# A change to a kernel

A Trainium2 kernel in raw Bass. Each change is traced through the code before it is run; then its result is given, and at the end why.

## The inputs

The reference program's inputs, by name, type and shape:

~~~text
x: float32 [16, 64, 512]
ctx_4096: float32 [16, 64, 512]
mask_BxSxS2_ff0: float32 [16, 64, 64]
g_xattn: float32 [2]
g_ffn: float32 [2]
L0_xattn_Wq: float32 [64, 64]
L0_xattn_bq: float32 [64]
L0_xattn_Wk: float32 [64, 64]
L0_xattn_bk: float32 [64]
L0_xattn_Wv: float32 [64, 64]
L0_xattn_bv: float32 [64]
L0_xattn_Wo: float32 [64, 64]
L0_xattn_bo: float32 [64]
L0_ffn_W_base: float32 [512, 512]
L0_ffn_b_base: float32 [512]
L0_ffn_W_router: float32 [8, 512]
L0_ffn_lora_A: float32 [8, 16, 512]
L0_ffn_lora_B: float32 [8, 512, 16]
L1_xattn_wq: float32 [512, 4096]
L1_xattn_wk: float32 [512, 1024]
L1_xattn_wv: float32 [512, 1024]
L1_xattn_wo: float32 [4096, 512]
L1_ffn_gate_qweight: int32 [64, 1376]
L1_ffn_gate_scales: float32 [4, 1376]
L1_ffn_gate_qzeros: int32 [4, 172]
L1_ffn_gate_g_idx: int32 [512]
L1_ffn_up_qweight: int32 [64, 1376]
L1_ffn_up_scales: float32 [4, 1376]
L1_ffn_up_qzeros: int32 [4, 172]
L1_ffn_up_g_idx: int32 [512]
L1_ffn_down_qweight: int32 [172, 512]
L1_ffn_down_scales: float32 [10, 512]
L1_ffn_down_qzeros: int32 [10, 64]
L1_ffn_down_g_idx: int32 [1376]
~~~

## The kernel

This version passes the check below. Parts that the changes do not touch are left out, as marked.

~~~python
from contextlib import ExitStack
import numpy as np
import concourse.bass as bass
from concourse import mybir
F32 = mybir.dt.float32
F32R = mybir.dt.float32r
I32 = mybir.dt.int32
U32 = mybir.dt.uint32
BF16 = mybir.dt.bfloat16
ALU = mybir.AluOpType
ACT = mybir.ActivationFunctionType
AX = mybir.AxisListType
P = 128
B, C, D = 16, 64, 512
TOK = B * C
NT = TOK // P
BT = P // C
DC = D // P
HALF = 512
NHALF = TOK // HALF
TPH = HALF // P
# ... lines 22 to 25 left out
BH = BT * LH
WG = P // BH
GW = 4
NE, RANK = 8, 16
# ... lines 30 to 35 stand in the diff
MATS = (("gate", D, INTER, GK), ("up", D, INTER, GK), ("down", INTER, D, GD))
ROW0 = (0, D, 2 * D)
COL0 = (0, INTER, 2 * INTER)
def inner(t):
    return min(P, INTER - P * t)
def carve(buf, *parts):
    views, at = {}, 0
    for name, length in parts:
        views[name] = buf[:, at:at + length]
        at += length
    assert at <= buf.shape[1]
    return views
def build_program(nc, a, out):
    with ExitStack() as top:
        def sbuf(ctx, name, shape, dt=F32):
            return ctx.enter_context(nc.sbuf_tensor(name, shape, dt))
        ps = top.enter_context(nc.psum_tensor("ps", [P, 8, 512], F32))
        x = sbuf(top, "x", [P, NT, D])
        ident = sbuf(top, "ident", [P, P])
# ... lines 55 to 61 left out
        g["piece_landed"] = [top.enter_context(nc.semaphore(f"piece_landed{i}")) for i in range(2)]
# ... lines 63 to 70 left out
        g["idx_landed"] = [top.enter_context(nc.semaphore(f"idx_landed{i}")) for i in range(2)]
        for name in ("high_ready", "low_ready", "lora_landed", "cleared", "scales_landed", "scales_step", "rest_ready", "parts_ready",
                     "rows_ready"):
            g[name] = top.enter_context(nc.semaphore(name))
        g["onehot"] = sbuf(top, "onehot", [P, 2 * D + INTER], BF16)
        g["rows"] = sbuf(top, "rows", [P, 2 * INTER + D], BF16)
# ... lines 77 to 87 stand in the diff
            g["wb_raw"] = views["wb_raw"].rearrange("p (c n) -> p c n", c=DC)
            g["la_raw"] = views["la_raw"].rearrange("p (c n) -> p c n", c=DC)
            for name in ("lb", "bb", "srow", "rest"):
                g[name] = views[name]
            g["gi"] = [views[name].bitcast(I32) for name in ("gi", "srow")]
            g["zq"] = [views[name].bitcast(I32) for name in ("zq0", "zq1")]
# ... lines 94 to 101 left out
        with ExitStack() as last:
            for name in ("xh", "xl"):
                g[name] = sbuf(last, name + "4", [P, DC, TOK], F32R)
            g["h"] = sbuf(last, "h", [P, NTI, TOK])
            g["wd"] = sbuf(last, "wd", [P, NTI, D])
            for name, cols in (("hh", TOK), ("hl", TOK), ("wdh", D), ("wdl", D)):
# ... lines 108 to 156 stand in the diff
    stats, mv, veps, rstd, mhalf = g["stats"], g["mv"], g["veps"], g["rstd"], g["mhalf"]
    with ExitStack() as ctx:
        def sb(name, shape, dt=F32):
            return ctx.enter_context(nc.sbuf_tensor(name, shape, dt))
        def sem(name):
            return ctx.enter_context(nc.semaphore(name))
        ctxt = sb("ctxt", [P, NT, D])
        w4 = sb("w4", [P, 4, P])
        bias = sb("bias", [P, 4])
# ... lines 166 to 170 left out
        xn = sb("xn", [P, 2, D])
# ... lines 172 to 176 left out
        mx = sb("mx", [P, D // P, BH])
        att = sb("att", [P, D // P, WIN, BH])
        sm = sb("sm", [P, D // P, BH])
        rs = sb("rs", [P, D // P, BH])
# ... lines 181 to 205 left out
        shifted = sem("shifted")
        exp_ready = sem("exp_ready")
# ... lines 208 to 218 left out
        S = [ps[:, 0, :], ps[:, 1, :]]
# ... lines 220 to 235 left out
        def _(sp):
# ... lines 237 to 239 left out
            sp.dma_start(w4[:, :, :], a["W4"].rearrange("p (j c) -> p j c", j=4)).then_inc(w4_landed, 16)
            sp.dma_start(ctxt[:, 0, :], cr[0:P, :]).then_inc(ctx_landed[0], 16)
# ... lines 242 to 248 stand in the diff
            for m in range(3):
                load_scales(sp, a, g, m)
            load_groups(sp, a, g, 1)
        @block.gpsimd
        def _(pool):
# ... lines 254 to 265 left out
            for s in range(NT + 1):
# ... lines 267 to 276 left out
                if s >= 1:
                    i = s - 1
                    for w in range(0, WIN // 2, 2):
# ... lines 280 to 282 left out
                        pool.tensor_tensor(r2[:, w:w + 2, :], r[:, w:w + 2, :], r[:, WIN // 2 + w:WIN // 2 + w + 2, :],
                                           ALU.add).then_inc(rsum_ready, 1)
            row_scales(pool, g, st)
        @block.scalar
        def _(act):
            act.dma_start(bias[:, :], a["bias"]).then_inc(small_landed, 16)
            act.dma_start(graw[:, :], a["gates"].partition_broadcast(P)).then_inc(small_landed, 16)
            act.dma_start(sel[:, :, :], a["sel"].rearrange("p (a b) -> p a b", a=2)).then_inc(tables_landed, 16)
            act.dma_start(ident[:, :], a["ident"]).then_inc(tables_landed, 16)
# ... lines 292 to 295 left out
            act.activation(gbo[:, :], bias[:, 3:4], ACT.Copy, scale=gate[:, 0:1]).then_inc(gate_ready, 1)
            act.wait_ge(pad_zeroed, 2)
            def project(i):
                act.wait_ge(qkv_done, 3 * i + 1)
                if i >= 2:
                    act.wait_ge(prod_ready, (PARTS - 1) * (i - 1))
                    act.wait_ge(last_prod_ready, i - 1)
                act.activation(q[:, i % 2, :], M, ACT.Identity, bias=bias[:, 0:1]).then_inc(qkv_ready, 1)
                act.wait_ge(qkv_done, 3 * i + 2)
                act.activation(kpad[:, i % 2, PAD_L:PAD_L + D], RING[0], ACT.Identity, bias=bias[:, 1:2])\
                   .then_inc(qkv_ready, 1)
                act.wait_ge(qkv_done, 3 * i + 3)
                if i >= 3:
                    act.wait_ge(r_ready, WIN * (i - 2))
                act.activation(vpad[:, i % 3, PAD_L:PAD_L + D], RING[1], ACT.Identity, bias=bias[:, 2:3])\
                   .then_inc(qkv_ready, 1)
            def output(i):
# ... lines 313 to 315 left out
                act.activation(o[:, :], M, ACT.Identity, bias=gbo[:, 0:1], scale=gate[:, 0:1]).then_inc(o_ready, 1)
# ... lines 317 to 413 left out
        def _(pe):
            pe.wait_ge(w4_landed, 16)
            def project(i):
                pe.wait_ge(xn_ready, i + 1)
                if i >= 3:
                    pe.wait_ge(o_ready, i - 2)
                pe.matmul(M, w4[:, 0, :], xn[:, i % 2, :], start=True, stop=True).then_inc(qkv_done, 1)
                pe.wait_ge(ctx_landed[i], 16)
                if i >= 3:
                    pe.wait_ge(r_ready, WIN * (i - 2))
                for j in (1, 2):
                    pe.matmul(RING[j - 1], w4[:, j, :], ctxt[:, i, :], start=True, stop=True).then_inc(qkv_done, 1)
            def reduce_heads(i, part):
# ... lines 427 to 432 left out
                for u in (2 * part, 2 * part + 1):
                    dst = S[u // 4][32 * (u % 4):32 * (u % 4) + 32, :]
# ... lines 435 to 506 left out
        last = dve.bn_aggr(g["mv"][:, i, :], g["stats"][:, i, :])
# ... lines 508 to 523 left out
        last = pe.transpose(g["ps"][:, banks[i % len(banks)], c * P:(c + 1) * P], xn[:, i % 2, c * P:(c + 1) * P], g["ident"][:, :])
# ... lines 525 to 548 left out
def three_passes(pe, dst, lhs, rhs, chunks, first=True, final=True):
    for c in range(chunks):
        (lh, ll), (rh, rl) = lhs(c), rhs(c)
        pe.matmul(dst, lh, rh, start=(first and c == 0), stop=False)
        pe.matmul(dst, lh, rl, start=False, stop=False)
        last = pe.matmul(dst, ll, rh, start=False, stop=(final and c == chunks - 1))
    return last
def lora_loads(sp, a, g):
    er = NE * RANK
    landed = g["lora_landed"]
# ... lines 559 to 575 left out
def scales_scalar(act, g, m, k):
    ncols = MATS[m][2]
    rows, rest, cols = g["rows"], g["rest"], slice(COL0[m], COL0[m] + ncols)
# ... lines 579 to 588 left out
def scales_pool(pool, g, m, k):
    ncols = MATS[m][2]
    cols = slice(COL0[m], COL0[m] + ncols)
    before = (g["srow"] if k == 0 else g["rest"])[0:96, 0:ncols]
    pool.wait_ge(g["scales_step"], 3 * m + (1 if k == 0 else 3))
    pool.tensor_tensor(g["rest"][0:96, 0:ncols], before, g["rows"][0:96, cols], ALU.subtract).then_inc(g["rest_ready"], 1)
def load_groups(sp, a, g, m):
    name, k, ncols, groups = MATS[m]
    landed = g["idx_landed"][m % 2]
# ... lines 598 to 605 left out
def routed_lora(nc, a, g):
    ps, x, ident, gate = g["ps"], g["x"], g["ident"], g["gate"]
    ER = NE * RANK
    with ExitStack() as ctx:
        def sb(name, shape, dt=F32):
            return ctx.enter_context(nc.sbuf_tensor(name, shape, dt))
        def sem(name):
            return ctx.enter_context(nc.semaphore("b_" + name))
        xn = sb("b_xn", [P, 2, D])
# ... lines 615 to 665 left out
        def _(sp):
            cT = a["ctxT"].rearrange("(c p) t -> p c t", p=P)
            for u in range(DC * NHALF):
                c, h = u % DC, u // DC
                if u >= 2:
                    sp.wait_ge(cl_ready, u - 1)
                if u == 2:
# ... lines 673 to 678 stand in the diff
            pool.wait_ge(g["lora_landed"], 16 * LORA_LOADS)
            pool.wait_ge(wh_ready, 1)
            pool.tensor_tensor(lal[:, :, :], la_raw[:, :, :], lah[:, :, :].bitcast(F32), ALU.subtract).then_inc(wl_ready, 1)
            pool.wait_ge(wh_ready, 2)
            pool.tensor_tensor(wbl[:, :, :], wb_raw[:, :, :], wbh[:, :, :].bitcast(F32), ALU.subtract).then_inc(wl_ready, 1)
            pool.wait_ge(gb_ready, 1)
            for i in range(NT):
                pool.wait_ge(n["xn_ready"], i + 1)
                pool.tensor_tensor(x[:, i, :], x[:, i, :], gb[:, :], ALU.add).then_inc(xb_ready, 1)
            for u in range(DC * NHALF):
                c, h = u % DC, u // DC
# ... lines 690 to 696 stand in the diff
        def _(act):
            act.wait_ge(g["lora_landed"], 16 * LORA_LOADS)
            act.activation(lah[:, :, :], la_raw[:, :, :], ACT.Copy).then_inc(wh_ready, 1)
            norm_scalar(act, g, n, XT)
            act.activation(wbh[:, :, :], wb_raw[:, :, :], ACT.Copy).then_inc(wh_ready, 1)
            act.activation(gb[:, :], bb[:, :], ACT.Copy, scale=gate[:, 2:3]).then_inc(gb_ready, 1)
            for h in range(NHALF):
                act.wait_ge(small_done, h + 1)
                act.activation(lgT[:, h * HALF:(h + 1) * HALF], ps[0:NE, SMALL[h], :], ACT.Copy).then_inc(small_ready, 1)
            for h in range(NHALF):
                act.wait_ge(small_done, NHALF + h + 1)
                act.activation(hT[:, h * HALF:(h + 1) * HALF], ps[:, SMALL[h], :], ACT.Copy).then_inc(small_ready, 1)
            act.wait_ge(diff_ready, 1)
            act.activation(e2[:, :], dl[:, :], ACT.Exp).then_inc(e2_ready, 1)
            for u in range(DC * NHALF):
# ... lines 712 to 718 stand in the diff
            norm_vector(dve, g, n, xn, XT)
            chain = [0]
# ... lines 721 to 747 left out
                    dve.tensor_scalar(g["rows"][z, COL0[m]:COL0[m] + ncols], gi[z, 0:ncols], 1.0, None, ALU.add)\
# ... lines 749 to 760 left out
            dve.tensor_tensor(dl[:, :], top8[:, :, 1], top8[:, :, 0], ALU.subtract).then_inc(diff_ready, 1)
# ... lines 762 to 780 left out
            dve.wait_ge(small_ready, 2 * NHALF)
# ... lines 782 to 802 left out
        def _(pe):
            norm_tensor(pe, g, n, xn, XT)
            pe.wait_ge(wl_ready, 1)
            def small(part, h):
                cols = slice(ER, ER + NE) if part == 0 else slice(0, ER)
                t = slice(h * HALF, (h + 1) * HALF)
                if part == 0:
                    pe.wait_ge(n["xl_ready"], TPH * (h + 1))
                else:
                    pe.wait_ge(small_ready, h + 1)
                three_passes(pe, ps[0:cols.stop - cols.start, SMALL[h], :], lambda c: (lah[:, c, cols], lal[:, c, cols]),
                             lambda c: (g["xh"][:, c, t], g["xl"][:, c, t]), DC).then_inc(small_done, 1)
# ... lines 815 to 817 left out
            pe.wait_ge(small_ready, NHALF)
# ... lines 819 to 828 left out
            def experts(i):
# ... lines 830 to 832 left out
                pe.transpose(ps[:, WX, 0:P], wx[:, i % 2, :], ident[:, :]).then_inc(wxT_done, 1)
# ... lines 834 to 841 left out
                experts(i)
def rotary_attention(nc, a, g):
# ... lines 844 to 866 stand in the diff
        def sb(name, shape, dt=F32):
            return ctx.enter_context(nc.sbuf_tensor(name, shape, dt))
        def sem(name):
            return ctx.enter_context(nc.semaphore("c_" + name))
        ch, cl = g["ch"], g["cl"]
        cs = sb("cs", [P, 2, C])
        woh = g["woh"] = sb("woh", [P, 2, GRP, D], F32R)
# ... lines 874 to 895 stand in the diff
        vproj_done = sem("vproj_done")
        vT_ready = sem("vT_ready")
        vtr_done = sem("vtr_done")
# ... lines 899 to 910 stand in the diff
        oh_ready, ol_ready = sem("oh_ready"), sem("ol_ready")
# ... lines 912 to 937 stand in the diff
                r = NROT * sl + p
                h = sl % NHALF
# ... lines 940 to 955 stand in the diff
                    due = piece_due(c, last)
# ... lines 957 to 966 stand in the diff
            with pool.Fori(0, PAIRS - 1) as b:
                steps(b, False)
            steps(PAIRS - 1, True)
            row_scales(pool, g, st)
# ... lines 971 to 980 stand in the diff
            def values_out(b, sl):
# ... lines 982 to 1014 stand in the diff
                if due:
                    piece, db, odd = due
# ... lines 1017 to 1024 stand in the diff
            for i in range(TPH, NT):
                norm_high(act, g, n, XT, i)
            values(0, 0)
            high_piece(act, g, 0, 0, O01)
            high_piece(act, g, 0, 0, O23)
# ... lines 1030 to 1037 left out
        def _(dve):
            def rotary(b, sl, p):
                r = NROT * sl + p
                count = NROT * SLOTS2 * b + r
                bank = ps[:, PROJ[BANK_OF[p]], :].rearrange("p (b t) -> p b t", t=C)
                dve.wait_ge(proj_done, count + 1)
                if r >= 2:
                    dve.wait_ge(rope_ready, count - 1)
                A = ra[:, r % 2, :].rearrange("p (b t) -> p b t", t=C)
                R_ = rb[:, r % 2, :].rearrange("p (b t) -> p b t", t=C)
                nb = HALF // C
                hd = DK // 2
                dve.tensor_tensor(A, bank, cs[:, 0, :].unsqueeze(1).broadcast_to([P, nb, C]), ALU.mult)
# ... lines 1051 to 1096 stand in the diff
                dve.scalar_tensor_tensor(x[:, i, :], ps[:, WO[c % 2], :], gate[:, 1:2], x[:, i, :], ALU.mult, ALU.add)\
                   .then_inc(x_ready, 1)
# ... lines 1099 to 1101 left out
            def step(b, c, last=False):
                sl, j = c // TPH, c % TPH
                early = last and c >= STEPS2 - TPH
                if tile_exists(c - 3, last) and not (last and c > STEPS2 - TPH):
                    low_out(b, c - 3)
# ... lines 1107 to 1132 stand in the diff
            for p in range(1, NROT):
# ... lines 1134 to 1140 stand in the diff
                for c in BODY:
                    step(b, c)
            for c in BODY:
                step(PAIRS - 1, c, last=True)
            row_variances(dve, g, st)
        @block.tensor
# ... lines 1147 to 1170 stand in the diff
                last.then_inc(proj_done, 1)
            def project_v(b, sl):
# ... lines 1173 to 1221 stand in the diff
                three_passes(pe, ps[:, WO[c % 2], :],
                             lambda h: (oh[:, c % 2, h * P:(h + 1) * P], ol[:, c % 2, h * P:(h + 1) * P]),
                             lambda h: (woh[:, head % 2, h, :], wol[:, head % 2, h, :]), GRP).then_inc(wo_done, 1)
# ... lines 1225 to 1244 stand in the diff
            norm_turn(pe, g, n, xn, XT, 0)
            norm_turn(pe, g, n, xn, XT, 1)
            norm_turn(pe, g, n, xn, XT, 2)
            norm_turn(pe, g, n, xn, XT, 3)
            project_v(0, 0)
            norm_turn(pe, g, n, xn, XT, 4)
            norm_turn(pe, g, n, xn, XT, 5)
            pe.wait_ge(n["xl_ready"], TPH)
# ... lines 1253 to 1268 left out
def load_unit(sp, a, g, u):
# ... lines 1270 to 1276 left out
    if m < 2:
        for c in range(DC):
            src = bass.AP(q.tensor, q.offset + rows_packed * c * ncols + P * t, [[ncols, rows_packed], [0, PACK], [1, w]])
            sp.dma_start(g["qraw"][:, u % 2, c * P:c * P + w], src).then_inc(g["q_landed"][u % 2], 16)
    else:
        src = bass.AP(q.tensor, q.offset + rows_packed * t * ncols, [[ncols, w // PACK], [0, PACK], [1, ncols]])
        sp.dma_start(g["qraw"][0:w, u % 2, :], src).then_inc(g["q_landed"][u % 2], 16)
def gate_up(nc, a, g):
    ps, x, ident, gate, h, wd = g["ps"], g["x"], g["ident"], g["gate"], g["h"], g["wd"]
    onehot, rows = g["onehot"], g["rows"]
    with ExitStack() as ctx:
        def sb(name, shape, dt=F32):
            return ctx.enter_context(nc.sbuf_tensor(name, shape, dt))
        def sem(name):
            return ctx.enter_context(nc.semaphore("d_" + name))
        xn = sb("d_xn", [P, 2, D])
# ... lines 1293 to 1308 left out
        Z, SC = (0, 1), (2, 3)
# ... lines 1310 to 1318 left out
        def landed(u):
# ... lines 1320 to 1361 left out
        def _(dve):
# ... lines 1363 to 1367 left out
            def unpack(u):
# ... lines 1369 to 1375 left out
                if m == 2:
                    dst = wd[0:inner(t), t, :]
                else:
                    if t >= 1:
                        dve.wait_ge(wl_ready, 2 * (t - 1) + m + 1)
                    dst = unit_view(wf[:, m, :], t, m)
# ... lines 1382 to 1407 left out
        def _(pe):
            def zeros_and_scales(u):
# ... lines 1410 to 1412 left out
                pieces = [(ROW0[m] + c * P, P, COL0[m] + t * P, c * P, inner(t)) for c in range(DC)]
                if m == 2:
                    pieces = [(ROW0[m] + t * P, inner(t), COL0[m], 0, D)]
# ... lines 1416 to 1466 left out
def down(nc, a, g, out):
    ps, x, gate, h, wd = g["ps"], g["x"], g["gate"], g["h"], g["wd"]
    with ExitStack() as ctx:
        def sb(name, shape, dt=F32):
            return ctx.enter_context(nc.sbuf_tensor(name, shape, dt))
        def sem(name):
            return ctx.enter_context(nc.semaphore("e_" + name))
# ... lines 1474 to 1482 left out
        def _(sp):
            rows = out.rearrange("b s d -> (b s) d")
# ... lines 1485 to 1507 left out
        def _(pe):
            for t in range(NTI):
# ... lines 1510 to 1512 left out
                for i in range(NT):
                    tok = slice(i * P, (i + 1) * P)
                    last = three_passes(pe, ps[:, i, :], lambda c: (hh[0:w, t % 2, tok], hl[0:w, t % 2, tok]),
                                        lambda c: (wdh[0:w, t % 2, :], wdl[0:w, t % 2, :]), 1,
                                        first=(t == 0), final=(t == NTI - 1))
# ... lines 1518 to 1568 left out
        for part in ("qweight", "scales", "qzeros", "g_idx"):
# ... lines 1570 to 1580 left out
~~~

## The check

Each version is built for the chip and then run in the instruction-level simulator with its race detector on. The run must end, and the outputs must be finite and agree with the reference within bounds. A version can fail by a data race, a semaphore race, a deadlock, NaN or inf, wrong values, a read of memory that it has not written, or a refusal by the build. The simulator fills memory that was never written with NaN and refuses most reads of bytes that still belong to an earlier tile. The race detector takes semaphore waits and drains, with what follows from them, as order. Queue order serves between TensorE's matmuls and transposes, except in the row-tile case below; on another engine it does not order a compute instruction's write after an earlier compute instruction's read, whatever the distance. It also counts as data races, when nothing orders them, two engines on one PSUM bank and 32-partition quadrant, reads included; two matmuls from different row tiles of one tiling mode into one bank and quadrant; and two Pool instructions in which different Q7 cores both read or both write the same 16 partitions, the cores being counted from each operand's start partition. A wait on an engine's compute instruction covers its earlier compute instructions. Most reads of SBUF or PSUM bytes last written under another tensor's name are refused, padding included.

## Change 1, to the kernel above

~~~diff
--- before.py
+++ after.py
@@ -30,6 +30,7 @@
 LORA_SCALE = 32.0 / 16.0
 NQ, NKV, DK = 32, 8, 128
 GRP = NQ // NKV
+PIECES = 6
 INTER, PACK, BITS = 1376, 8, 4
 NTI = -(-INTER // P)
 GK, GD = D // 128, INTER // 128
@@ -77,11 +78,10 @@
         with ExitStack() as first:
             g["stage"] = sbuf(first, "stage", [P, 2, 2 * D])
             shared = sbuf(first, "shared", [P, 8 * TOK])
-            views = carve(shared, ("qT", GRP * TOK), ("kT", TOK), ("vT", HALF), ("mask", NT * C), ("ra", 2 * HALF), ("rb", 2 * HALF))
-            g["qT"] = views["qT"].rearrange("p (h t) -> p h t", h=GRP)
+            views = carve(shared, ("qT", GRP * TOK), ("kT", TOK), ("vT", HALF), ("ra", 2 * HALF), ("rb", 2 * HALF))
+            g["qT"] = views["qT"].rearrange("p (i b h t) -> p i b h t", i=NT, b=BT, h=GRP)
             g["kT"] = views["kT"]
             g["vT"] = views["vT"]
-            g["mask"] = views["mask"].rearrange("p (i k) -> p i k", i=NT)
             g["ra"], g["rb"] = (views[name].rearrange("p (b t) -> p b t", b=2) for name in ("ra", "rb"))
             views = carve(shared, ("wb_raw", DC * D), ("la_raw", DC * (NE * RANK + NE)), ("lb", D), ("bb", D), ("gi", INTER),
                           ("srow", INTER), ("rest", INTER), ("zq0", INTER // PACK), ("zq1", INTER // PACK))
@@ -108,49 +108,45 @@
                 g[name] = sbuf(last, name, [P, 2, cols], F32R)
             gate_up(nc, a, g)
             down(nc, a, g, out)
-KV, Q01, Q23, O01, O23 = range(5)
+WK, Q01, Q23, WV, O01, O23 = range(PIECES)
 def piece_number(pair, odd, piece):
-    return 10 * pair + 5 * odd + piece
-def stage_view(g, odd, piece):
-    buf = g["stage"][:, (5 * odd + piece) % 2, :]
-    if piece == KV:
-        return buf.rearrange("p (j c n) -> p j c n", j=2, c=DC)
+    return PIECES * (2 * pair + odd) + piece
+def stage_view(g, piece):
+    buf = g["stage"][:, piece % 2, :]
+    if piece in (WK, WV):
+        return buf[:, 0:DC * DK].rearrange("p (c n) -> p c n", c=DC)
     if piece in (Q01, Q23):
         return buf.rearrange("p (c n) -> p c n", c=DC)
     return buf.rearrange("p (h n) -> p h n", h=2)
 def piece_view(g, odd, piece, part):
-    if piece == KV:
-        return g["wkv" + part][:, :, :, :]
+    if piece in (WK, WV):
+        return g["wkv" + part][:, 0 if piece == WK else 1, :, :]
     if piece in (Q01, Q23):
-        half = piece - Q01
+        half = 0 if piece == Q01 else 1
         return g["wq" + part][:, :, half * 2 * DK:(half + 1) * 2 * DK]
     half = piece - O01
     return g["wo" + part][:, odd, 2 * half:2 * half + 2, :]
 def load_piece(sp, a, g, pair, odd, piece, first=False):
     if not first:
         sp.wait_ge(g["low_ready"], piece_number(pair, odd, piece) - 1)
-    dst = stage_view(g, odd, piece)
-    landed = g["piece_landed"][(5 * odd + piece) % 2]
+    dst = stage_view(g, piece)
+    landed = g["piece_landed"][piece % 2]
     kv, w = 2 * pair + odd, 2 * DK
-    if piece == KV:
-        for j, name in enumerate(("wk", "wv")):
-            src = a[name].rearrange("(c p) n -> p c n", p=P)[:, :, bass.ds(kv * DK, DK)]
-            sp.dma_start(dst[:, j, :, :], src).then_inc(landed, 16)
+    if piece in (WK, WV):
+        src = a["wk" if piece == WK else "wv"].rearrange("(c p) n -> p c n", p=P)[:, :, bass.ds(kv * DK, DK)]
     elif piece in (Q01, Q23):
-        src = a["wq"].rearrange("(c p) n -> p c n", p=P)[:, :, bass.ds((2 * kv + piece - Q01) * w, w)]
-        sp.dma_start(dst, src).then_inc(landed, 16)
+        src = a["wq"].rearrange("(c p) n -> p c n", p=P)[:, :, bass.ds((2 * kv + (0 if piece == Q01 else 1)) * w, w)]
     else:
         src = a["wo"][bass.ds((2 * kv + piece - O01) * w, w), :].rearrange("(h p) n -> p h n", p=P)
-        sp.dma_start(dst, src).then_inc(landed, 16)
+    sp.dma_start(dst, src).then_inc(landed, 16)
 def landed_count(pair, odd, piece):
-    n = 5 * odd + piece
-    return 96 * pair + 16 * sum(2 if k % 5 == KV else 1 for k in range(n % 2, n + 1, 2))
+    return 16 * (PIECES // 2 * (2 * pair + odd) + piece // 2 + 1)
 def high_piece(act, g, pair, odd, piece):
-    act.wait_ge(g["piece_landed"][(5 * odd + piece) % 2], landed_count(pair, odd, piece))
-    act.activation(piece_view(g, odd, piece, "h"), stage_view(g, odd, piece), ACT.Copy).then_inc(g["high_ready"], 1)
+    act.wait_ge(g["piece_landed"][piece % 2], landed_count(pair, odd, piece))
+    act.activation(piece_view(g, odd, piece, "h"), stage_view(g, piece), ACT.Copy).then_inc(g["high_ready"], 1)
 def low_piece(pool, g, pair, odd, piece):
     pool.wait_ge(g["high_ready"], piece_number(pair, odd, piece) + 1)
-    pool.tensor_tensor(piece_view(g, odd, piece, "l"), stage_view(g, odd, piece),
+    pool.tensor_tensor(piece_view(g, odd, piece, "l"), stage_view(g, piece),
                        piece_view(g, odd, piece, "h").bitcast(F32), ALU.subtract).then_inc(g["low_ready"], 1)
 def windowed_attention(nc, a, g):
     ps, x, ident, gate = g["ps"], g["x"], g["ident"], g["gate"]
@@ -242,7 +238,7 @@
             for i in range(1, NT):
                 sp.dma_start(x[:, i, :], xr[i * P:(i + 1) * P, :]).then_inc(x_landed[i], 16)
                 sp.dma_start(ctxt[:, i, :], cr[i * P:(i + 1) * P, :]).then_inc(ctx_landed[i], 16)
-            load_piece(sp, a, g, 0, 0, KV, first=True)
+            load_piece(sp, a, g, 0, 0, WK, first=True)
             load_piece(sp, a, g, 0, 0, Q01, first=True)
             lora_loads(sp, a, g)
             load_groups(sp, a, g, 0)
@@ -673,6 +669,7 @@
                     load_groups(sp, a, g, 2)
                 sp.dma_start(c_raw[:, u % 2, :], cT[:, c, h * HALF:(h + 1) * HALF]).then_inc(c_landed[u % 2], 16)
             load_piece(sp, a, g, 0, 0, Q23)
+            load_piece(sp, a, g, 0, 0, WV)
             load_piece(sp, a, g, 0, 0, O01)
         @block.gpsimd
         def _(pool):
@@ -690,7 +687,7 @@
                 t = slice(h * HALF, (h + 1) * HALF)
                 pool.wait_ge(ch_ready, u + 1)
                 pool.tensor_tensor(cl[:, c, t], c_raw[:, u % 2, :], ch[:, c, t].bitcast(F32), ALU.subtract).then_inc(cl_ready, 1)
-            for piece in (KV, Q01, Q23):
+            for piece in (WK, Q01, Q23, WV):
                 low_piece(pool, g, 0, 0, piece)
             row_scales(pool, g, st)
         @block.scalar
@@ -712,7 +709,7 @@
                 c, h = u % DC, u // DC
                 act.wait_ge(c_landed[u % 2], 16 * (u // 2 + 1))
                 act.activation(ch[:, c, h * HALF:(h + 1) * HALF], c_raw[:, u % 2, :], ACT.Copy).then_inc(ch_ready, 1)
-            for piece in (KV, Q01, Q23):
+            for piece in (WK, Q01, Q23, WV):
                 high_piece(act, g, 0, 0, piece)
         @block.vector
         def _(dve):
@@ -844,23 +841,27 @@
     ps, x, ident, gate = g["ps"], g["x"], g["ident"], g["gate"]
     wqh, wql, wkvh, wkvl = g["wqh"], g["wql"], g["wkvh"], g["wkvl"]
     SCALE = float(np.float32(1.0) / np.sqrt(np.float32(DK)))
-    SLOTS = NKV * NHALF
-    STEPS = SLOTS * TPH
     NROT = 1 + GRP
-    PIECE_OF = {(0, 1): KV, (0, 2): Q01, (1, 0): Q23, (1, 1): O01, (1, 2): O23}
+    HP = GRP // 2
+    GROUPS = HP * BT
+    PACK2 = 2 * C
+    KEYS = GROUPS * C
     PAIRS, SLOTS2, STEPS2 = NKV // 2, 2 * NHALF, 2 * NHALF * TPH
     HEAD = 5
     BODY = range(HEAD, HEAD + STEPS2)
+    PIECE_AT = {1: WK, 2: Q01, 3: Q23, 4: WV, 5: O01, 6: O23}
+    ROTARY_OF = {0: (0, 1), 1: (2, 3), 2: (4,), 3: ()}
+    BANK_OF = (0, 1, 0, 1, 0)
     def projecting(c, last):
         return not (last and c // TPH + 1 >= SLOTS2)
     def tile_exists(c, last):
         return c >= 0 and not (last and c >= STEPS2)
     def piece_due(c, last):
-        sl = c // TPH
-        if last and sl // NHALF + 1 >= 2:
+        nxt = c // NT + 1
+        piece = PIECE_AT.get(c % NT)
+        if piece is None or (last and nxt >= 2):
             return None
-        piece = PIECE_OF.get((sl % NHALF, c % TPH))
-        return None if piece is None else (piece, (sl // NHALF + 1) // 2, (sl // NHALF + 1) % 2)
+        return piece, nxt // 2, nxt % 2
     def step_number(b, c):
         return STEPS2 * b + c
     with ExitStack() as ctx:
@@ -874,22 +875,21 @@
         wol = g["wol"] = sb("wol", [P, 2, GRP, D], F32R)
         vh = sb("vh", [P, NT, DK], F32R)
         vl = sb("vl", [P, NT, DK], F32R)
-        s = sb("s", [P, 2, GRP, C])
-        mx = sb("c_mx", [P, GRP])
-        sm = sb("c_sm", [P, GRP])
-        rs = sb("c_rs", [P, 2, GRP])
-        bd = sb("bd", [P, 2, GRP, P])
-        ah = sb("ah", [P, GRP * P], F32R)
-        al = sb("al", [P, GRP * P], F32R)
+        mask = sb("mask", [P, NT, BT * C])
+        xn = sb("c_xn", [P, 2, D])
+        s, pr = (xn[:, j, :].rearrange("p (b k) -> p b k", b=2) for j in range(2))
+        mn = sb("c_mn", [P, 2, GROUPS])
+        sm = sb("c_sm", [P, 2, GROUPS])
+        rs = sb("c_rs", [P, 2, GROUPS])
+        ah = sb("ah", [P, KEYS], F32R)
+        al = sb("al", [P, KEYS], F32R)
         oh = sb("oh", [P, 2, GRP * P], F32R)
         ol = sb("ol", [P, 2, GRP * P], F32R)
-        xn = bd[:, :, :, :].rearrange("p b h k -> p b (h k)")
         n = norm_sems(sem, "n")
         st = stat_sems(sem)
         low_ready = g["low_ready"]
-        qT, kT, vT, mask, ra, rb = (g[name] for name in ("qT", "kT", "vT", "mask", "ra", "rb"))
+        qT, kT, vT, ra, rb = (g[name] for name in ("qT", "kT", "vT", "ra", "rb"))
         loaded = sem("loaded")
-        bd_zeroed = sem("bd_zeroed")
         proj_done = sem("proj_done")
         rope_a = sem("rope_a")
         rope_ready = sem("rope_ready")
@@ -899,12 +899,10 @@
         vh_ready, vl_ready = sem("vh_ready"), sem("vl_ready")
         sc_done = sem("sc_done")
         masked = sem("masked")
-        max_ready = sem("max_ready")
-        shifted = sem("shifted")
+        min_ready = sem("min_ready")
         exp_ready = sem("exp_ready")
-        sum_ready = sem("sum_ready")
         rs_ready = sem("rs_ready")
-        bd_ready = sem("bd_ready")
+        pr_ready = sem("pr_ready")
         aT_done = sem("aT_done")
         ah_ready, al_ready = sem("ah_ready"), sem("al_ready")
         pv_done = sem("pv_done")
@@ -912,26 +910,36 @@
         wo_done = sem("wo_done")
         x_ready = sem("x_ready")
         PROJ = (0, 1)
-        SCB = (2, 3)
-        TR, PV, WO = 4, 5, (6, 7)
+        SC, TR, PV, WO = 2, 3, (4, 5), (6, 7)
         XT = (2, 3, 6, 7)
+        def half_of(bank, c):
+            at = (c % 2) * KEYS
+            return ps[:, bank, at:at + KEYS]
+        def weighted_sum(c):
+            at = (c % 2) * KEYS
+            return ps[:, PV[0]:PV[1] + 1, at:at + KEYS].rearrange("p k (h q) -> p k h q", h=GRP)
+        def by_batch(buf, c):
+            return buf[:, c % 2, :].rearrange("p (h k q) -> p k h q", h=GRP, k=BT)
+        def value_banks(b, sl):
+            return (PV[0], PV[1]) if sl == 0 and isinstance(b, int) and b == 0 else (PROJ[1], PROJ[1])
         block = ctx.enter_context(nc.Block())
         @block.sync
         def _(sp):
             sp.dma_start(cs[:, :, :], a["rope"].rearrange("p (a t) -> p a t", a=2)).then_inc(loaded, 16)
-            sp.dma_start(mask[:, :, :], a["mask"].rearrange("(i b) q k -> (b q) i k", b=BT)).then_inc(loaded, 16)
+            for r in range(2):
+                for k in range(BT):
+                    sp.dma_start(mask[r * C:(r + 1) * C, :, k * C:(k + 1) * C],
+                                 a["mask"].rearrange("(i b) q k -> b q i k", b=BT)[k]).then_inc(loaded, 16)
             load_piece(sp, a, g, 0, 0, O23)
             with sp.Fori(0, PAIRS - 1) as b:
-                for piece in range(5):
+                for piece in range(PIECES):
                     load_piece(sp, a, g, b, 1, piece)
-                for piece in range(5):
+                for piece in range(PIECES):
                     load_piece(sp, a, g, b + 1, 0, piece)
-            for piece in range(5):
+            for piece in range(PIECES):
                 load_piece(sp, a, g, PAIRS - 1, 1, piece)
             load_unit(sp, a, g, 0)
             load_unit(sp, a, g, 1)
-        BANK_OF = (0, 0, 1, 0, 1)
-        ROTARY_OF = {0: (0,), 1: (1, 2), 2: (3,), 3: (4,)}
         @block.gpsimd
         def _(pool):
             def rotary_sum(b, sl, p):
@@ -940,16 +948,16 @@
                 pool.wait_ge(rope_a, SLOTS2 * NROT * b + r + 1)
                 if sl >= 1:
                     pool.wait_ge(sc_done, STEPS2 * b + max(TPH * (sl - 1), 1))
-                dst = (kT[:, :] if p == 0 else qT[:, p - 1, :])[:, h * HALF:(h + 1) * HALF]
-                pool.tensor_tensor(dst, ra[:, r % 2, :], rb[:, r % 2, :], ALU.add).then_inc(rope_ready, 1)
-            def shift(b, c):
-                pool.wait_ge(max_ready, STEPS2 * b + c + 1)
-                pool.tensor_tensor(s[:, c % 2, :, :], s[:, c % 2, :, :],
-                                   mx[:, :].unsqueeze(2).broadcast_to([P, GRP, C]), ALU.subtract).then_inc(shifted, 1)
+                if p == 0:
+                    pool.tensor_tensor(kT[:, h * HALF:(h + 1) * HALF], ra[:, r % 2, :], rb[:, r % 2, :], ALU.add)\
+                        .then_inc(rope_ready, 1)
+                else:
+                    turn = lambda buf: buf[:, r % 2, :].rearrange("p (i b t) -> p i b t", i=TPH, b=BT)
+                    pool.tensor_tensor(qT[:, h * TPH:(h + 1) * TPH, :, p - 1, :], turn(ra), turn(rb), ALU.add)\
+                        .then_inc(rope_ready, 1)
             def steps(b, last):
                 for c in range(STEPS2):
                     sl, j = c // TPH, c % TPH
-                    shift(b, c)
                     if projecting(c, last):
                         for p in ROTARY_OF[j]:
                             rotary_sum(b, sl + 1, p)
@@ -957,10 +965,7 @@
                     if due:
                         piece, db, odd = due
                         low_piece(pool, g, b + db, odd, piece)
-            rotary_sum(0, 0, 0)
-            pool.wait_ge(n["xt_done"], NT)
-            pool.memset(bd[:, :, :, :], 0.0).then_inc(bd_zeroed, 1)
-            for p in range(1, NROT):
+            for p in range(NROT):
                 rotary_sum(0, 0, p)
             low_piece(pool, g, 0, 0, O01)
             low_piece(pool, g, 0, 0, O23)
@@ -971,10 +976,15 @@
         @block.scalar
         def _(act):
             def high_part(b, piece, odd):
-                if piece == KV:
-                    act.wait_ge(vproj_done, SLOTS2 * b + NHALF * odd)
-                elif piece in (Q01, Q23):
-                    act.wait_ge(proj_done, NROT * (SLOTS2 * b + NHALF * odd - 1) + 2 * (piece - Q01) + 3)
+                before = SLOTS2 * b + NHALF * odd
+                if piece == WK:
+                    act.wait_ge(proj_done, NROT * (before - 1) + 1)
+                elif piece == Q01:
+                    act.wait_ge(proj_done, NROT * (before - 1) + 3)
+                elif piece == Q23:
+                    act.wait_ge(proj_done, NROT * before)
+                elif piece == WV:
+                    act.wait_ge(vproj_done, before)
                 else:
                     act.wait_ge(wo_done, step_number(b, NT * (odd - 1)) + 1)
                 high_piece(act, g, b, odd, piece)
@@ -982,33 +992,35 @@
                 act.wait_ge(vproj_done, SLOTS2 * b + sl + 1)
                 if sl >= 1:
                     act.wait_ge(vtr_done, SLOTS2 * b + sl)
-                act.activation(vT, ps[:, PROJ[1], :], ACT.Copy).then_inc(vT_ready, 1)
+                act.activation(vT, ps[:, value_banks(b, sl)[0], :], ACT.Copy).then_inc(vT_ready, 1)
             def values(b, sl):
                 h = sl % NHALF
                 act.wait_ge(vtr_done, SLOTS2 * b + sl + 1)
                 if sl >= NHALF:
                     act.wait_ge(pv_done, step_number(b, TPH * (sl - 1)))
-                act.activation(vh[:, h * TPH:(h + 1) * TPH, :], ps[:, TR, :].rearrange("p (i d) -> p i d", i=TPH),
+                act.activation(vh[:, h * TPH:(h + 1) * TPH, :],
+                               ps[:, value_banks(b, sl)[1], :].rearrange("p (i d) -> p i d", i=TPH),
                                ACT.Copy).then_inc(vh_ready, 1)
             def exps(b, c):
-                act.wait_ge(shifted, step_number(b, c) + 1)
-                act.activation(s[:, c % 2, :, :], s[:, c % 2, :, :], ACT.Exp).then_inc(exp_ready, 1)
+                act.wait_ge(min_ready, step_number(b, c) + 1)
+                for u in range(GROUPS):
+                    part = s[:, c % 2, u * C:(u + 1) * C]
+                    act.activation(part, part, ACT.Exp, scale=-1.0, bias=mn[:, c % 2, u:u + 1],
+                                   accum_out=sm[:, c % 2, u:u + 1]).then_inc(exp_ready, 1)
             def turned(b, c):
                 act.wait_ge(aT_done, step_number(b, c) + 1)
                 if c >= 1:
                     act.wait_ge(pv_done, step_number(b, c))
-                act.activation(ah[:, :], ps[:, TR, :], ACT.Copy).then_inc(ah_ready, 1)
+                act.activation(ah[:, :], half_of(TR, c), ACT.Copy).then_inc(ah_ready, 1)
             def high_out(b, c):
                 act.wait_ge(pv_done, step_number(b, c) + 1)
                 if c >= 2:
                     act.wait_ge(wo_done, step_number(b, c) - 1)
-                act.activation(oh[:, c % 2, :], ps[:, PV, :], ACT.Copy).then_inc(oh_ready, 1)
+                act.activation(by_batch(oh, c), weighted_sum(c), ACT.Copy).then_inc(oh_ready, 1)
             def step(b, c, last=False):
                 sl, j = c // TPH, c % TPH
                 if tile_exists(c - 2, last):
                     turned(b, c - 2)
-                if projecting(c, last) and j == 2:
-                    values(b, sl + 1)
                 if tile_exists(c, last):
                     exps(b, c)
                 due = piece_due(c, last)
@@ -1017,8 +1029,10 @@
                     high_part(b + db, piece, odd)
                 if tile_exists(c - 2, last):
                     high_out(b, c - 2)
-                if projecting(c, last) and j == 0:
+                if projecting(c, last) and j == 2:
                     values_out(b, sl + 1)
+                if projecting(c, last) and j == 3:
+                    values(b, sl + 1)
             for i in range(TPH):
                 norm_high(act, g, n, XT, i)
             values_out(0, 0)
@@ -1051,46 +1065,39 @@
                 dve.tensor_tensor(R_[0:hd], bank[hd:DK], cs[0:hd, 1, :].unsqueeze(1).broadcast_to([hd, nb, C]), ALU.mult)
                 dve.tensor_tensor(R_[hd:DK], bank[0:hd], cs[hd:DK, 1, :].unsqueeze(1).broadcast_to([hd, nb, C]), ALU.mult)\
                    .then_inc(rope_a, 1)
-            def maximum(b, c):
+            def minimum(b, c):
                 i, m = c % NT, step_number(b, c)
                 dve.wait_ge(sc_done, m + 1)
                 if c >= 2:
-                    dve.wait_ge(bd_ready, 2 * (m - 1))
-                bank = ps[:, SCB[c % 2], :].rearrange("p (h k) -> p h k", h=GRP)
-                for k in range(BT):
-                    rows = slice(k * C, (k + 1) * C)
-                    dve.scalar_tensor_tensor(s[rows, c % 2, :, :], bank[rows, :, k * C:(k + 1) * C], SCALE,
-                                             mask[rows, i, :].unsqueeze(1).broadcast_to([C, GRP, C]), ALU.mult, ALU.add)\
-                       .then_inc(masked, 1)
-                dve.wait_ge(masked, 2 * (m + 1))
-                if c >= 1:
-                    dve.wait_ge(shifted, m)
-                dve.tensor_reduce(mx[:, :], s[:, c % 2, :, :], AX.X, ALU.max).then_inc(max_ready, 1)
-            def sums(b, c):
+                    dve.wait_ge(pr_ready, m - 1)
+                dve.scalar_tensor_tensor(s[:, c % 2, :].rearrange("p (h k) -> p h k", h=HP),
+                                         half_of(SC, c).rearrange("p (h k) -> p h k", h=HP), -SCALE,
+                                         mask[:, i, :].unsqueeze(1).broadcast_to([P, HP, BT * C]), ALU.mult, ALU.subtract)\
+                   .then_inc(masked, 1)
+                dve.wait_ge(masked, m + 1)
+                dve.tensor_reduce(mn[:, c % 2, :], s[:, c % 2, :].rearrange("p (u k) -> p u k", u=GROUPS), AX.X, ALU.min)\
+                   .then_inc(min_ready, 1)
+            def probabilities(b, c):
                 m = step_number(b, c)
-                dve.wait_ge(exp_ready, m + 1)
-                dve.tensor_reduce(sm[:, :], s[:, c % 2, :, :], AX.X, ALU.add).then_inc(sum_ready, 1)
-                dve.wait_ge(sum_ready, m + 1)
-                dve.reciprocal(rs[:, c % 2, :], sm[:, :]).then_inc(rs_ready, 1)
+                dve.wait_ge(exp_ready, GROUPS * (m + 1))
+                dve.reciprocal(rs[:, c % 2, :], sm[:, c % 2, :]).then_inc(rs_ready, 1)
                 dve.wait_ge(rs_ready, m + 1)
                 if c >= 2:
                     dve.wait_ge(aT_done, m - 1)
-                for k in range(BT):
-                    rows = slice(k * C, (k + 1) * C)
-                    dve.tensor_tensor(bd[rows, c % 2, :, k * C:(k + 1) * C], s[rows, c % 2, :, :],
-                                      rs[rows, c % 2, :].unsqueeze(2).broadcast_to([C, GRP, C]), ALU.mult)\
-                       .then_inc(bd_ready, 1)
+                dve.tensor_tensor(pr[:, c % 2, :].rearrange("p (u k) -> p u k", u=GROUPS),
+                                  s[:, c % 2, :].rearrange("p (u k) -> p u k", u=GROUPS),
+                                  rs[:, c % 2, :].unsqueeze(2).broadcast_to([P, GROUPS, C]), ALU.mult).then_inc(pr_ready, 1)
             def low_values(b, sl):
                 i0 = sl % NHALF * TPH
                 dve.wait_ge(vh_ready, SLOTS2 * b + sl + 1)
-                dve.tensor_tensor(vl[:, i0:i0 + TPH, :], ps[:, TR, :].rearrange("p (i d) -> p i d", i=TPH),
+                dve.tensor_tensor(vl[:, i0:i0 + TPH, :], ps[:, value_banks(b, sl)[1], :].rearrange("p (i d) -> p i d", i=TPH),
                                   vh[:, i0:i0 + TPH, :].bitcast(F32), ALU.subtract).then_inc(vl_ready, 1)
             def low_turned(b, c):
                 dve.wait_ge(ah_ready, step_number(b, c) + 1)
-                dve.tensor_tensor(al[:, :], ps[:, TR, :], ah[:, :].bitcast(F32), ALU.subtract).then_inc(al_ready, 1)
+                dve.tensor_tensor(al[:, :], half_of(TR, c), ah[:, :].bitcast(F32), ALU.subtract).then_inc(al_ready, 1)
             def low_out(b, c):
                 dve.wait_ge(oh_ready, step_number(b, c) + 1)
-                dve.tensor_tensor(ol[:, c % 2, :], ps[:, PV, :], oh[:, c % 2, :].bitcast(F32), ALU.subtract).then_inc(ol_ready, 1)
+                dve.tensor_tensor(by_batch(ol, c), weighted_sum(c), by_batch(oh, c).bitcast(F32), ALU.subtract).then_inc(ol_ready, 1)
             def add(b, c, last):
                 i, m = c % NT, step_number(b, c)
                 dve.wait_ge(wo_done, m + 1)
@@ -1107,26 +1114,27 @@
                 if tile_exists(c - 2, last):
                     low_turned(b, c - 2)
                 if tile_exists(c, last):
-                    maximum(b, c)
-                if projecting(c, last):
-                    rotary(b, sl + 1, ROTARY_OF[j][0])
-                    if j == 2:
-                        low_values(b, sl + 1)
+                    minimum(b, c)
+                units = ROTARY_OF[j] if projecting(c, last) else ()
+                for p in units[:1]:
+                    rotary(b, sl + 1, p)
                 if tile_exists(c - 3, last):
                     add(b, c - 3, last)
                 if early and tile_exists(c - 2, last):
                     low_out(b, c - 2)
                 if tile_exists(c, last):
-                    sums(b, c)
-                if projecting(c, last) and j == 1:
-                    rotary(b, sl + 1, ROTARY_OF[j][1])
+                    probabilities(b, c)
+                for p in units[1:]:
+                    rotary(b, sl + 1, p)
+                if projecting(c, last) and j == 3:
+                    low_values(b, sl + 1)
             norm_rows(dve, g, n, xn, 0)
             norm_rows(dve, g, n, xn, 1)
             for i in range(2, NT):
                 norm_rows(dve, g, n, xn, i)
                 norm_low(dve, g, n, XT, i - 2)
                 if i == 3:
-                    dve.wait_ge(loaded, 32)
+                    dve.wait_ge(loaded, 16 * (1 + 2 * BT))
                     rotary(0, 0, 0)
             norm_low(dve, g, n, XT, NT - 2)
             norm_low(dve, g, n, XT, NT - 1)
@@ -1134,7 +1142,6 @@
                 rotary(0, 0, p)
                 if p == 2:
                     low_values(0, 0)
-            dve.wait_ge(bd_zeroed, 1)
             for c in range(HEAD):
                 step(0, c)
             with dve.Fori(0, PAIRS - 1) as b:
@@ -1147,24 +1154,22 @@
         def _(pe):
             def project(b, sl, p):
                 h = sl % NHALF
-                count = NROT * (SLOTS2 * b + sl) + p
+                count = NROT * (SLOTS2 * b + sl)
                 t = slice(h * HALF, (h + 1) * HALF)
                 dst = ps[:, PROJ[BANK_OF[p]], :]
                 if p == 0 and sl >= 1:
-                    pe.wait_ge(rope_a, count - 1)
-                elif p == 1:
                     pe.wait_ge(rope_a, count)
-                elif p == 2:
-                    pe.wait_ge(vT_ready, SLOTS2 * b + sl + 1)
-                elif p >= 3:
-                    pe.wait_ge(rope_a, count - 1)
-                pieces = 10 * b + 5 * (sl // NHALF)
+                elif p == 1 and sl >= 1:
+                    pe.wait_ge(vl_ready, SLOTS2 * b + sl)
+                elif p >= 2:
+                    pe.wait_ge(rope_a, count + p - 1)
+                pieces = PIECES * (2 * b + sl // NHALF)
                 if p == 0:
-                    pe.wait_ge(low_ready, pieces + KV + 1)
+                    pe.wait_ge(low_ready, pieces + WK + 1)
                     last = three_passes(pe, dst, lambda k: (wkvh[:, 0, k, :], wkvl[:, 0, k, :]),
                                         lambda k: (ch[:, k, t], cl[:, k, t]), DC)
                 else:
-                    pe.wait_ge(low_ready, pieces + Q01 + (p - 1) // 2 + 1)
+                    pe.wait_ge(low_ready, pieces + (Q01 if p <= 2 else Q23) + 1)
                     cols = slice((p - 1) * DK, p * DK)
                     last = three_passes(pe, dst, lambda k: (wqh[:, k, cols], wql[:, k, cols]),
                                         lambda k: (g["xh"][:, k, t], g["xl"][:, k, t]), DC)
@@ -1173,49 +1178,56 @@
                 h = sl % NHALF
                 t = slice(h * HALF, (h + 1) * HALF)
                 if sl >= 1:
-                    pe.wait_ge(rope_a, NROT * (SLOTS2 * b + sl))
-                three_passes(pe, ps[:, PROJ[1], :], lambda k: (wkvh[:, 1, k, :], wkvl[:, 1, k, :]),
+                    pe.wait_ge(rope_a, NROT * (SLOTS2 * b + sl) + 4)
+                pe.wait_ge(low_ready, PIECES * (2 * b + sl // NHALF) + WV + 1)
+                three_passes(pe, ps[:, value_banks(b, sl)[0], :], lambda k: (wkvh[:, 1, k, :], wkvl[:, 1, k, :]),
                              lambda k: (ch[:, k, t], cl[:, k, t]), DC).then_inc(vproj_done, 1)
             def turn_v(b, sl):
                 pe.wait_ge(vT_ready, SLOTS2 * b + sl + 1)
-                if sl >= 1:
-                    pe.wait_ge(al_ready, step_number(b, TPH * (sl - 1)) + 1)
                 for i in range(TPH):
-                    last = pe.transpose(ps[:, TR, i * P:(i + 1) * P], vT[:, i * P:(i + 1) * P], ident[:, :])
+                    last = pe.transpose(ps[:, value_banks(b, sl)[1], i * P:(i + 1) * P], vT[:, i * P:(i + 1) * P], ident[:, :])
                 last.then_inc(vtr_done, 1)
             def scores(b, c):
-                m = step_number(b, c)
+                m, i = step_number(b, c), c % NT
                 if c % TPH == 0:
                     pe.wait_ge(rope_ready, NROT * (SLOTS2 * b + c // TPH + 1))
                 if c >= 2:
-                    pe.wait_ge(masked, 2 * (m - 1))
-                t = slice(c % NT * P, (c % NT + 1) * P)
-                for h in range(GRP):
-                    last = pe.matmul(ps[:, SCB[c % 2], h * P:(h + 1) * P], qT[:, h, t], kT[:, t], start=True, stop=True)
+                    pe.wait_ge(masked, m - 1)
+                dst = half_of(SC, c)
+                for hp in range(HP):
+                    for k in range(BT):
+                        u = hp * BT + k
+                        last = pe.matmul(dst[:, u * C:(u + 1) * C],
+                                         qT[:, i, k, 2 * hp:2 * hp + 2, :].rearrange("p h t -> p (h t)"),
+                                         kT[:, i * P + k * C:i * P + (k + 1) * C], start=True, stop=True)
                 last.then_inc(sc_done, 1)
-            def turn(b, c, end):
+            def turn(b, c):
                 m = step_number(b, c)
-                pe.wait_ge(bd_ready, 2 * (m + 1))
-                if c >= 1:
-                    pe.wait_ge(al_ready, m)
-                if c == 0:
-                    pe.wait_ge(vl_ready, 1)
-                elif c % TPH == 1 and projecting(c, end):
-                    pe.wait_ge(vl_ready, SLOTS2 * b + c // TPH + 2)
-                for h in range(GRP):
-                    last = pe.transpose(ps[:, TR, h * P:(h + 1) * P], bd[:, c % 2, h, :], ident[:, :])
+                pe.wait_ge(pr_ready, m + 1)
+                if c >= 2:
+                    pe.wait_ge(al_ready, m - 1)
+                dst = half_of(TR, c)
+                for hp in range(HP):
+                    last = pe.transpose(dst[:, hp * P:(hp + 1) * P], pr[:, c % 2, hp * P:(hp + 1) * P], ident[:, :])
                 last.then_inc(aT_done, 1)
             def weighted(b, c):
                 m, i = step_number(b, c), c % NT
                 pe.wait_ge(al_ready, m + 1)
-                if c >= 1:
-                    pe.wait_ge(ol_ready, m)
-                three_passes(pe, ps[:, PV, :], lambda k: (vh[:, i, :], vl[:, i, :]),
-                             lambda k: (ah[:, :], al[:, :]), 1).then_inc(pv_done, 1)
+                if c >= 2:
+                    pe.wait_ge(ol_ready, m - 1)
+                if c % TPH == 0:
+                    pe.wait_ge(vl_ready, SLOTS2 * b + c // TPH + 1)
+                passes = ((vh, ah), (vh, al), (vl, ah))
+                for u, (v, w) in enumerate(passes):
+                    for k in range(BT):
+                        rows = slice(k * C, (k + 1) * C)
+                        last = pe.matmul(half_of(PV[k], c), v[rows, i, :], w[rows, :],
+                                         start=(u == 0), stop=(u == len(passes) - 1))
+                last.then_inc(pv_done, 1)
             def project_out(b, c):
                 m, head = step_number(b, c), c // NT
                 if c % NT == 0:
-                    pe.wait_ge(low_ready, 10 * b + 5 * head + O23 + 1)
+                    pe.wait_ge(low_ready, PIECES * (2 * b + head) + O23 + 1)
                 pe.wait_ge(ol_ready, m + 1)
                 if c >= 2:
                     pe.wait_ge(x_ready, m - 1)
@@ -1225,20 +1237,21 @@
             def step(b, c, last=False):
                 sl, j = c // TPH, c % TPH
                 more = projecting(c, last)
+                units = ROTARY_OF[j] if more else ()
                 if tile_exists(c - 2, last):
-                    turn(b, c - 2, last)
-                if more:
-                    project(b, sl + 1, ROTARY_OF[j][0])
-                    if j == 2:
-                        turn_v(b, sl + 1)
+                    turn(b, c - 2)
+                for p in units[:1]:
+                    project(b, sl + 1, p)
                 if tile_exists(c - 3, last):
                     project_out(b, c - 3)
                 if tile_exists(c - 2, last):
                     weighted(b, c - 2)
-                if more and j == 0:
+                for p in units[1:]:
+                    project(b, sl + 1, p)
+                if more and j == 2:
                     project_v(b, sl + 1)
-                if more and j == 1:
-                    project(b, sl + 1, ROTARY_OF[j][1])
+                if more and j == 3:
+                    turn_v(b, sl + 1)
                 if tile_exists(c + 1, last):
                     scores(b, c + 1)
             project(0, 0, 0)
~~~

### Trace

1. The diff, hunk by hunk.
- `PIECES = 6` is added.
- `shared` loses `mask`; `qT` becomes `p i b h t`.
- Pieces are now `WK, Q01, Q23, WV, O01, O23`; stage slot, `piece_landed` and `landed_count` follow `piece % 2`.
- The first load is `WK`; `routed_lora` gains the load, high and low parts of `WV`.
- New tables `PIECE_AT`, `ROTARY_OF`, `BANK_OF`, and a new `piece_due`.
- Buffers: `mask` [P,8,128], `c_xn` holding `s` and `pr`, `mn/sm/rs` [P,2,4], `ah/al` [P,256]; `bd` is removed.
- Semaphores: `min_ready` and `pr_ready` come in place of `max_ready` and `bd_ready`; `bd_zeroed`, `shifted` and `sum_ready` go.
- Banks: `SC, TR, PV, WO = 2, 3, (4, 5), (6, 7)`, with `half_of`, `weighted_sum` and `value_banks`.
- SP issues four mask DMAs on `loaded`.
- Pool: strided `qT` write; `shift` and the memset are removed.
- ACT: new `high_part` waits, `exps` with `accum_out`, `values_out` and `values` moved.
- DVE: `minimum`, `probabilities`, `loaded` wait of 80.
- PE: new waits in `project` and `project_v`; `scores`, `turn` and `weighted` use half banks.

2. Piece counts. `landed_count(0,0,·)` gives 16, 16, 32, 32, 48, 48 for pieces 0 to 5; head (0,1) `WK` gives 16·(3+0+1) = 64; (3,1) `O23` gives 16·(21+2+1) = 384, the 24th DMA on that semaphore. Each piece is one DMA. Piece n waits for `low_ready ≥ n-1`, the low part of piece n-2, which last read the same slot. In `routed_lora`, Q23, WV and O01 wait for 1, 2 and 3, and Pool produces 1 to 4 there. O23 waits for 4. No cycle and no ambiguous count.

3. Mask and space. Each mask DMA moves dst [64,8,64] from src `[k]` as `q i k` = [64,8,64]; r = 0,1 and k = 0,1 cover the whole tile. `loaded` reaches 16·5 = 80, which equals `16 * (1 + 2 * BT)`. Space per partition grows by 4 KiB (mask) + 4 KiB (`c_xn`) − 4 KiB (`bd`) − 2 KiB (`s`) − 2 KiB (`ah`, `al`), about 0 in all once `c_xn` is set against `bd`: +8 − 8 = 0 KiB. No pressure is added.

4. Shapes and operands. `KEYS` = 4·64 = 256, so `half_of` gives columns 0:256 or 256:512. The stationary operand of `scores`, `qT[:, i, k, 2*hp:2*hp+2, :]`, is 128 contiguous columns; the output is [128,64] at column u·64. `minimum` reads one PSUM tensor and one SBUF tensor from partition 0. In `weighted`, rows 0:64 go to bank 4 and rows 64:128 to bank 5, so the two row tiles use different banks. Whether a float32r matmul may use a 64-row tile at partition 64, the Trainium skill does not say; nothing printed refuses it.

5. Projection banks in the prologue, sl = 0, `BANK_OF = (0,1,0,1,0)`. p=2 waits `rope_a ≥ 1` (reader of bank 0), p=3 waits 2, p=4 waits 3. For sl = 1, p=0 waits `rope_a ≥ 5`, which covers the DVE rotaries p=3 and p=4; p=1 follows it on the PE queue and also waits `vl_ready ≥ 1`. `project_v(0,0)` uses bank 4 and `turn_v(0,0)` bank 5. `weighted(0,0)` waits `vl_ready ≥ 1`, which follows `vh_ready`, `vtr_done` and `vT_ready`, so both banks are free. Lines 1253 to 1268 of the PE prologue are left out.

6. `s` and `pr` alias `c_xn`. `minimum(0,0)` waits `sc_done ≥ 1`, and that covers the earlier PE transposes that read `xn`. The removed `xt_done` wait guarded only the removed memset; ACT's wait on `shifted` is replaced by `act.wait_ge(min_ready, ...)`. Both are accounted for.

7. Bank 2: can `scores(c+1)` write one half while `minimum(c)` reads the other? Before the change `SCB[c % 2]` put the two in banks 2 and 3. Now both are `half_of(SC, c)` in bank 2 on all 128 partitions.
- The reader: `dve.wait_ge(sc_done, m + 1)`, then the `scalar_tensor_tensor` on `half_of(SC, c)`. This orders it after `scores(c)` only, not after `scores(c+1)`.
- The writer: `if c >= 2: pe.wait_ge(masked, m - 1)`. For tile c+1 this is `masked ≥ c`, which is `minimum(c-1)`, not `minimum(c)`.
- Indirect order, PE step 0: waits are `rope_a ≥ 5`, `vl_ready ≥ 1`, `low_ready ≥ 1` and `≥ 2`. All DVE increments among them come from the prologue, before `minimum(0,0)`. `scores(0,1)` has no wait of its own. It writes columns 256:512 with nothing ordering it against the read of 0:256.
- Step 1: p=2 waits `rope_a ≥ 6` and p=3 waits `≥ 7`, both from DVE step 0; `scores(0,2)` waits `masked ≥ 1`. `minimum(0,1)` stays unordered.
- Step 2: `turn(0)` waits `pr_ready ≥ 1`; `weighted(0)` waits `al_ready ≥ 1`, and `low_turned(0)` stands before `minimum(2)` in DVE's step; `project_v` waits `rope_a ≥ 9`, from DVE step 1. `scores(0,3)` is unordered with `minimum(0,2)`.
- Step 6: `project_out(3)` waits `ol_ready ≥ 4` (`low_out(3)`, before `minimum(6)`) and `x_ready ≥ 2`. The gap is the same, and it persists in the last pair until no tile c+1 exists.
The Trainium skill, "PSUM — Partial Sum Buffer", states that two engines on one bank and quadrant collide even at disjoint columns, and that guarding must go by bank and quadrant. The check counts the same. This is a PE write against a DVE read on bank 2, with no order in either direction.

8. Bank 3, the same question. Of `al_ready`, `turn(c)` itself waits only for `≥ m-1`. But `weighted(c-1)`, in the previous PE step, waits `al_ready ≥ m`, which is `low_turned(c-1)`, itself behind `ah_ready`. Both readers of the other half are finished. In the other direction `turned(c)` waits `aT_done ≥ m+1`. Closed by `pe.wait_ge(al_ready, m + 1)`.

9. Banks 4 and 5. `weighted(c-2)` waits `ol_ready ≥ m-1` itself, but `project_out(c-3)` just before it waits `ol_ready, m + 1` for tile c-3, covering `low_out(c-3)` and through `oh_ready` also `high_out(c-3)`. ACT and DVE reads are chained by `oh_ready`. The `start=True` of each tile clears only bits of a finished group. Ordered.

10. Softmax. `s = -SCALE·score - mask`, `mn` is its minimum, and `exp(-s + mn)` is the shifted exponential. `exp_ready` counts 4 per tile, matching `GROUPS * (m + 1)`. `exps(c)` rewrites `sm[:, c % 2]` after `min_ready ≥ m+1`, which covers the reciprocal of tile c-2. Whether `accum_out` overwrites or adds to `sm`, the Trainium skill does not say, so no finding rests on it. After the transpose, rows are (k, key) and columns (hp, head, query), which fits `weighted_sum` as `k (h q)`.

11. Weighing. Piece counts, space, projection banks and banks 3 to 5 close on printed waits. Bank 2 does not: `scores(0,1)` and `minimum(0,0)` are unordered on every schedule, already in step 0 of the attention loop. A build refusal of a new operand form is possible but has no printed ground. The forecast is a data race, a PSUM bank conflict on bank 2.

Verdict before the run: it fails with a data race (chance of passing: 6 in 100).

### Result

The version failed with a data race.

~~~text
PsumBankConflict: PSUM bank conflict (core 0): PE WRITE(ps) and the earlier DVE READ(ps) both use PSUM bank 2, partitions 0-31, and nothing orders them: the earlier instruction is DVE instruction #428 and engine PE is only synchronized with DVE instructions through #427.
Prior Instruction I-3549 : DVE TensorScalarPtr wait:S[c_sc_done]>=1 out=[dt.float32@c_xn_set:[[1024, 128], [1, 256]]] in=[dt.float32@ps_set+1024:[[4096, 128], [1, 256]], -0.0883883461356163, dt.float32@mask_set:[[1024, 128], [0, 2], [1, 128]]] op0=AluOpType.mult reverse0=False op1=AluOpType.subtract reverse1=False apply_transpose=False is_tensor_scalar_addr=False is_scalar_tensor_tensor=True is_tensor_tensor_scan=False negate_second_output=False  update:S[c_masked]++1
Current Instruction I-4574 :  PE Matmult out=[dt.float32@ps_set+1280:[[4096, 128], [1, 64]]] in=[dt.float32@shared_set+4224:[[8192, 128], [1, 64]], dt.float32@shared_set+512:[[8192, 128], [1, 128]]] start_tensor_calc=True stop_tensor_calc=True tile_size=(128, 128) tile_position=(0, 0) 
~~~

## Trying a fix

Step 7 of the trace found this fault: DVE #428 is the read in `minimum(0, 0)`, columns 0:256 of bank 2, and the PE write at offset 1280 is `scores(0, 1)`, column 256, ordered only through #427. A repair must make `scores` of each tile wait for the preceding tile's `masked`.

~~~diff
--- before.py
+++ after.py
@@ -1192,6 +1192,6 @@
                 if c % TPH == 0:
                     pe.wait_ge(rope_ready, NROT * (SLOTS2 * b + c // TPH + 1))
-                if c >= 2:
-                    pe.wait_ge(masked, m - 1)
+                if c >= 1:
+                    pe.wait_ge(masked, m)
                 dst = half_of(SC, c)
                 for hp in range(HP):
~~~

`masked` rises once per tile, so `masked >= m` covers the read of tile m-1 before `scores` writes bank 2; the read of tile m already waits for `sc_done`. The risk is a cycle: `minimum(c)` needs `scores(c)` from PE step c-1 and `turn(c-2)` early in step c, never `scores(c+1)`. Banks 3 to 5 and the shared projection bank 1 have waits of their own. A refusal of a 64-row tile or a fault in a left-out part remains possible. Chance of passing: 82 in 100.

The patched version passed the check.

The run confirms that the wait orders bank 2 and that the new wait closes no cycle; the patched version was not run on a chip. It cures the fault. It gives up the overlap of `scores(c + 1)` with the bank read of `minimum(c)`, and the two column halves stay. "A repair must" wait on `masked` is too strong: `pe.wait_ge(min_ready, m)` at the same place would also order the pair, but later.

## Why change 1 failed

A guard on PSUM goes by bank and 32-partition quadrant, not by column, as the Trainium skill, "PSUM — Partial Sum Buffer", states. Before the change the same two-tile-back wait was enough, because `SCB[c % 2]` gave neighbouring tiles different banks. On a chip, overlap in time raises `PSUM_COLLISION` and the reader mostly gets wrong data, so the harm is real (not run).

The trace in hindsight. Step 7 decided it. Step 5 rested partly on the left-out PE prologue. The failing run reached the race detector, so the build accepted the 64-row form that step 4 doubted; step 10 doubted only whether `accum_out` overwrites or adds. The patched version keeps both `accum_out` and the 64-row operands of `weighted`, so its passing run settles those doubts for the simulator, but not for the chip. That run also agrees with steps 8 and 9, whose waits the patch leaves as they were.

To carry over. When a double buffer in PSUM moves from two banks to two column halves of one bank, recheck the order of every write: where the halves share quadrants, it must be ordered, before or after, with the other engine's read of the immediately preceding tile. The writer's own wait can give that order, or an earlier wait in its queue, as on banks 3 to 5. A wait two tiles back is enough by itself only while the buffers are in separate banks or separate 32-partition quadrants.
